# A change to a kernel

A Trainium2 kernel in raw Bass. Each change is traced through the code before it is run; then its result is given, and at the end why.

## The kernel

This version passes the check below. Parts that the changes do not touch are left out, as marked.

~~~python
import math
from contextlib import ExitStack
import concourse.bass as bass
from concourse import mybir
F32 = mybir.dt.float32
F32R = mybir.dt.float32r
I32 = mybir.dt.int32
ACT = mybir.ActivationFunctionType
ALU = mybir.AluOpType
AX = mybir.AxisListType
P = 128
EPS = 1e-5
GATE_FLOOR = 0.25
def adaln_block(nc, x, w1, w2t, b2, mask, u1, v1, u2, v2, b1_main, b1_tail, b2f, ct, wmod, out):
    NB, TOK, D = x.shape
    FB = D // P
    TT = TOK // P
    R = u1.shape[1]
    RB = R // P
    INTER = u2.shape[0]
    IB = -(-INTER // P)
    HALF = 512
    NH = D // HALF
    width = [min(P, INTER - P * i) for i in range(IB)]
    assert width[-1] == P // 2 and TOK == HALF and IB % 2 == 0 and NB % 2 == 0 and RB == 2
    REACH = 70
    def band_cols(s):
        return max(0, P * s - REACH), min(D, P * (s + 1) + REACH)
    off_band = []
    for s in range(FB):
        lo_c, hi_c = band_cols(s)
        for a, e in ((0, lo_c), (hi_c, D)):
# ... lines 33 to 38 stand in the diff
    x_tiles = x.rearrange("b (n p) d -> b n p d", p=P)
    out_tiles = out.rearrange("b (n p) d -> b n p d", p=P)
    x2_dram = nc.dram_tensor("x2_dram", [NB, TOK, D], F32, kind="Internal").ap()
    x2_tiles = x2_dram.rearrange("b (n p) d -> b n p d", p=P)
    pt_dram = nc.dram_tensor("pt_dram", [NB, P, 2, RB, TOK], F32, kind="Internal").ap()
    ga_dram = nc.dram_tensor("ga_dram", [NB, 1, D], F32, kind="Internal").ap()
    gb_dram = nc.dram_tensor("gb_dram", [NB, 1, D], F32, kind="Internal").ap()
    gbb2_dram = nc.dram_tensor("gbb2_dram", [NB, 1, D], F32, kind="Internal").ap()
    with ExitStack() as ctx:
        def sem(name):
            return ctx.enter_context(nc.semaphore(name))
        bank = ctx.enter_context(nc.psum_tensor("bank", [P, 8, HALF], F32))
        def nbytes(shape):
            return -(-math.prod(shape[1:]) * 4 // 32) * 32
        def tiles_from(at, *tiles):
            made = []
            for name, shape, *dt in tiles:
                made.append(nc.alloc_sbuf_tensor_at(name, shape, dt[0] if dt else F32, offset=at))
                at += nbytes(shape)
            return made, at
        RING = 12
        B1_AT = 1152
        LOW = B1_AT + nbytes([P, IB, 2])
        RAW_AT = LOW + 2 * nbytes([P, RB, 2 * INTER])
        PT_AT = RAW_AT + nbytes([P, TT, D])
        U2_AT = PT_AT + nbytes([P, TT, D])
        (b1_sb,), _ = tiles_from(B1_AT, ("b1_sb", [P, IB, 2]))
        (attn_hi, attn_lo), LENT_AT = tiles_from(
# ... lines 67 to 84 stand in the diff
        b2f_rows = c_pad[0:FB * NB].rearrange("p k c -> p (k c)")[:, 0:P]
        gbb2_rows = b2f_rows
        (xs0, xs2, nrm, pt_st), WM_AT = tiles_from(
# ... lines 88 to 93 stand in the diff
        (u1_lo,), _ = tiles_from(WM_AT, ("u1_lo", [P, FB, R], F32R))
        (h_hi, h_lo), RING_END = tiles_from(
            RING_AT, ("h_hi", [P, RING, TOK], F32R), ("h_lo", [P, RING, TOK], F32R))
        (w2t_sb, wm_first), _ = tiles_from(RING_AT, ("w2t_sb", [P, FB, D]), ("wm_first", [P, FB, HALF]))
        (bn1, minus_half, minus_one, eps, tick, rstd), SBUF_END = tiles_from(
            RING_END, ("bn1", [P, TT, 2, 6]), ("minus_half", [P, TT]), ("minus_one", [P, TT]),
            ("eps", [P, TT]), ("tick", [P, 1]), ("rstd", [P, NT, TT]))
        (v1_hi, v1_lo, x2t, pt, u2_hi, u2_lo, v2_hi, v2_lo, act, act_hi, act_lo, z_hi, z_lo, v2g, gb_bc,
         gbb2_bc), _ = tiles_from(
            LOW, ("v1_hi", [P, RB, 2 * INTER], F32R), ("v1_lo", [P, RB, 2 * INTER], F32R), ("x2t", [P, TT, D]),
            ("pt", [P, 2, 2, RB, TOK], F32R), ("u2_hi", [P, IB, R], F32R), ("u2_lo", [P, IB, R], F32R),
            ("v2_hi", [P, RB, D], F32R), ("v2_lo", [P, RB, D], F32R), ("act", [P, 2, TOK]),
            ("act_hi", [P, 4, TOK], F32R), ("act_lo", [P, 4, TOK], F32R), ("z_hi", [P, RB, TOK], F32R),
            ("z_lo", [P, RB, TOK], F32R), ("v2g", [P, RB, D]), ("gb_bc", [P, D]), ("gbb2_bc", [P, D]))
        (raw,), _ = tiles_from(RAW_AT, ("raw", [P, 3, RB * HALF]))
# ... lines 109 to 122 left out
        attn_hi_ready = sem("attn_hi_ready")
# ... lines 124 to 138 left out
        ga_first = sem("ga_first")
# ... lines 140 to 144 left out
        pick_made = sem("pick_made")
        beta_zeroed = sem("beta_zeroed")
        beta_mm = sem("beta_mm")
        beta_hi_ready = sem("beta_hi_ready")
        beta_lo_ready = sem("beta_lo_ready")
        beta2_mm = sem("beta2_mm")
# ... lines 151 to 156 stand in the diff
        xs_in = [[sem(f"xs_in{p}{n}") for n in range(TT)] for p in range(2)]
        x2_out = [sem(f"x2_out{n}") for n in range(TT)]
        bn1_done = sem("bn1_done")
        mv1_ready = sem("mv1_ready")
        ve_ready = sem("ve_ready")
# ... lines 162 to 166 left out
        hi_ready = sem("hi_ready")
        lo_ready = sem("lo_ready")
        y_done = sem("y_done")
        gelu_done = sem("gelu_done")
        g_ready = sem("g_ready")
# ... lines 172 to 205 left out
        GH = FB * NB // 2
# ... lines 207 to 253 left out
        for q, (a, e) in enumerate(GROUPS):
            for name, base, at in (("gate", 0, 0), ("up", INTER, UP)):
                whole = (e - a) // P * P
# ... lines 257 to 262 left out
            full, rest = (e - a) // P, (e - a) % P
# ... lines 264 to 266 left out
            if rest:
                for r in range(RB):
                    cols, rows = slice(r * P, (r + 1) * P), slice(r * rest, (r + 1) * rest)
# ... lines 270 to 276 left out
        def raw_part(slot, part):
            _, rows, blocks, n, off, _, _ = part
            if isinstance(rows, int):
                rows = slice(0, rows)
            return raw[rows, slot, off:off + blocks * n].rearrange("p (k n) -> p k n", k=blocks)
        raw_count = []
        seen = [0, 0, 0]
# ... lines 284 to 294 left out
        def _(sp):
            def tile_in_xs(t, n):
                ready, _ = source_in(t, n)
# ... lines 298 to 302 left out
            sp.dma_start(b2_sb[:], b2[:, :]).then_inc(const_in, 16)
# ... lines 304 to 309 left out
            for k in range(FB):
                rows = slice(k * P, (k + 1) * P)
                sp.dma_start(w1_sb[:, k, :], w1[rows, :]).then_inc(w_in[k], 16)
                sp.dma_start(w2t_sb[:, k, :], w2t[rows, :]).then_inc(w_in[k], 16)
# ... lines 314 to 337 left out
            for k in range(FB):
                sp.dma_start(ga_dram[:, 0, k * P:(k + 1) * P], gate_rows[k * NB:(k + 1) * NB, :]).then_inc(ga_out, 16)
            sp.wait_ge(ga_out, 16 * FB)
            def gates_a_in(b, h):
                sp.wait_ge(g_ready, (b - 1) * 8 + h * TT + TT)
                cols = slice(h * HALF, (h + 1) * HALF)
                sp.dma_start(ga_bc[:, cols], ga_dram[b, :, cols].broadcast_to([P, HALF])).then_inc(ga_in[h], 16)
# ... lines 345 to 354 left out
            def raw_load(m):
                if m >= 3:
                    sp.wait_ge(w_ready, m - 2)
                for part in pieces[m]:
                    sp.dma_start(raw_part(m % 3, part), part[0]).then_inc(raw_in[m % 3], 16)
# ... lines 360 to 391 left out
            for b in range(NB):
                if b + 3 < NB:
                    next_x2(NB + b + 3)
                if b == 0:
                    sp.wait_ge(y_done, FB * NB)
# ... lines 397 to 400 left out
                if b == 1:
                    sp.wait_ge(gb_ready, 1)
                    for k in range(FB):
                        sp.dma_start(gb_dram[:, 0, k * P:(k + 1) * P], gate_rows[k * NB:(k + 1) * NB, :]).then_inc(gb_out, 16)
# ... lines 405 to 408 left out
                if b == NB - 2:
                    sp.wait_ge(n_ready, NT * 8)
# ... lines 411 to 420 left out
            def gates_in(b):
# ... lines 422 to 424 left out
                sp.dma_start(gb_bc[:], gb_dram[b].broadcast_to([P, D])).then_inc(gb_in, 16)
                if not at_start(b):
                    sp.wait_ge(x2_biased, b * 8)
                sp.dma_start(gbb2_bc[:], gbb2_dram[b].broadcast_to([P, D])).then_inc(gbb2_in, 16)
# ... lines 429 to 458 left out
        def _(pe):
# ... lines 460 to 468 left out
            for k in range(FB):
                pe.wait_ge(w_in[k], 32)
                if k == FB - 1:
                    pe.wait_ge(flag_known, 1)
                    dense = nc.tensor.value_load(dense_flag[0:1, 0:1].bitcast(I32))
# ... lines 474 to 479 left out
            def mod_product(q):
                pe.wait_ge(wm_in[WM_PLACE[q]], 16 * len(before(q)) + 16)
                if q < 2:
                    pe.wait_ge(masked_ready, q + 1)
                elif q < 4:
                    pe.wait_ge(mod_read, q - 1)
# ... lines 486 to 492 stand in the diff
                    j = k % 4
                    last = nc.tensor.matmul(bank[32 * j:32 * j + 32, mod_bank(q), :], c_pad[:, k, :],
                                            wm_chunk(q)[:, k, :], start=(k < 4), stop=(k >= 4),
                                            skip_group_check=True)
# ... lines 497 to 500 left out
            def mod_turn(q):
                pe.wait_ge(mod_rows_ready, q + 1)
                for j in range(4):
                    cols = slice(j * P, (j + 1) * P)
                    last = nc.tensor.transpose(bank[:, mod_bank(q), cols], mod_rows[:, q % 2, cols], ident[:])
                last.then_inc(mod_turned, 1)
            def turn(t, k):
                i = t * FB + k
                if k % 4 == 0:
                    pe.wait_ge(n_ready, t * 8 + k + 4)
# ... lines 511 to 517 stand in the diff
                    last = nc.tensor.transpose(bank[:, turn_bank(i), n * P:(n + 1) * P],
                                               nrm[:, n, k * P:(k + 1) * P], ident[:])
                last.then_inc(turned, 1)
            def shift_product(v, acc, w_hi, w_lo, s, start, stop):
                nc.tensor.matmul(acc, sh_hi[:, v, s, :], w_hi, start=start, stop=False, skip_group_check=True)
                nc.tensor.matmul(acc, sh_hi[:, v, s, :], w_lo, start=False, stop=False, skip_group_check=True)
                return nc.tensor.matmul(acc, sh_lo[:, v, s, :], w_hi, start=False, stop=stop, skip_group_check=True)
            def attn_shift(s, a, e, start, stop):
                h = a // HALF
                return shift_product(0, bank[0:NB, 6 + h, a - h * HALF:e - h * HALF], attn_hi[:, s, a:e],
                                     attn_lo[:, s, a:e], s, start, stop)
            def beta_first_half():
# ... lines 530 to 533 left out
                for part in near[0][:-1]:
                    attn_shift(*part, part == near[0][0], False)
                bias_rows(0)
            def beta_product(h, whole):
                if h == 0:
                    pe.wait_ge(sh_lo_ready, 2)
                else:
                    pe.wait_ge(mod_read, 4)
                    for part in near[1][:-1]:
                        attn_shift(*part, part == near[1][0], False)
                    bias_rows(1)
                if whole:
                    if h == 0:
                        pe.wait_ge(dn_lo, len(off_band))
                    for part in far[h]:
                        attn_shift(*part, False, False)
                attn_shift(*near[h][-1], False, True).then_inc(beta_mm, 1)
            def bias_rows(h):
                for k in range(h * FB // 2, (h + 1) * FB // 2):
                    cols = slice(k % 4 * P, (k % 4 + 1) * P)
                    nc.tensor.matmul(bank[0:NB, 6 + h, cols], b2_sb[:, k:k + 1].to_broadcast([P, NB]), ident[:],
                                     start=False, stop=False, skip_group_check=True)
# ... lines 556 to 563 left out
            def beta2_turn():
                pe.wait_ge(beta2_row_ready, 1)
                for r in range(RB):
                    last = nc.tensor.transpose(bank[:, 7, R + r * NB:R + (r + 1) * NB],
                                               beta2_row[:, 0, r * P:(r + 1) * P], ident[0:NB, 0:NB])
                last.then_inc(beta2_turned, 1)
            def gate_turn(at, turned_sem):
                nc.tensor.transpose(bank[0:FB * NB, at, 0:P], gate_feat[:].rearrange("p k b -> p (k b)"),
                                    ident[:]).then_inc(turned_sem, 1)
            def first_gates_turn(h):
                pe.wait_ge(mod_placed, 5 + h)
                pe.wait_ge(beta_lo_ready, h + 1)
                nc.tensor.transpose(bank[0:GH, 6 + h, 0:P],
                                    gate_feat[:, h * FB // 2:(h + 1) * FB // 2, :].rearrange("p k b -> p (k b)"),
                                    ident[:]).then_inc(ga_turned, 1)
            def first_gates(h):
                rows = (h + 1) * GH
                pe.wait_ge(ga_rows_ready, h + 1)
                for j in range(4):
                    k = 4 * h + j
                    last = nc.tensor.matmul(bank[:, 6 + h, j * P:(j + 1) * P],
                                            ident[0:rows, k * NB:k * NB + 1].to_broadcast([rows, P]),
# ... lines 586 to 591 stand in the diff
                    pe.wait_ge(gelu_done, b * 8 + u - TT + 1)
                for part in near[h][first:last]:
                    s, a, e = part
                    if n == 0:
                        pe.wait_ge(lo_ready, b * FB + s + 1)
                        if b == 0 and h == 0:
                            pe.wait_ge(attn_lo_ready, BAND_ORDER.index(s) + 1)
                    y_part(b, u, part, part == near[h][0])
            def y_end(b, u, whole):
                n, h = u % TT, u // TT
                if whole:
                    pe.wait_ge(lo_ready, b * FB + FB)
                    if b == 0:
# ... lines 605 to 615 stand in the diff
                y_end(b, u, whole)
            def y_part(b, u, part, start):
                s, a, e = part
# ... lines 619 to 625 stand in the diff
                t = NB + b
                pe.wait_ge(lo_ready, t * FB + k + 1)
                if k == 0:
                    if b < 2:
                        pe.wait_ge(gelu_done, FB * NB - 2 + 2 * b)
                    else:
                        pe.wait_ge(pt_lo_ready, b * 2 - 2)
                slot = (t * FB + k) % RING
                for r in range(RB):
                    cols = slice(r * P, (r + 1) * P)
                    last = three(bank[:, p_bank(b, r), :], u1_hi[:, k, cols], u1_lo[:, k, cols],
                                 h_hi[:, slot, :], h_lo[:, slot, :], k == 0, k == FB - 1)
                last.then_inc(p_step, 1)
            def first_parts(at):
                for u in range(TT):
                    y_near(0, u, at, at + 1)
            def first_batch(whole):
                pe.wait_ge(masked_ready, FB)
                if whole:
                    for n, (s, a, e) in enumerate(off_band):
# ... lines 646 to 648 left out
                    pe.wait_ge(dn_masked, len(off_band))
# ... lines 650 to 671 left out
                beta_product(0, whole)
                mod_product(5)
                mod_turn(4)
                for u in range(TT):
                    y_end(0, u, whole)
                first_gates_turn(0)
                beta_product(1, whole)
                first_gates(0)
                mod_turn(5)
                y(0, 4, whole)
                first_gates_turn(1)
                y(0, 5, whole)
                first_gates(1)
# ... lines 685 to 691 stand in the diff
                q = 5 + b
                turn(b, 4)
                turn(b, 5)
                y_near(b, 0, 0, 4)
# ... lines 696 to 698 left out
                y_end(b, 0, whole)
                y(b, 1, whole)
# ... lines 701 to 703 left out
                y(b, 2, whole)
                if q < NCHUNK:
                    mod_product(q)
                y(b, 3, whole)
                turn(b + 1, 0)
                y(b, 4, whole)
# ... lines 710 to 712 left out
                y(b, 5, whole)
                turn(b + 1, 2)
                y(b, 6, whole)
# ... lines 716 to 718 left out
                y(b, 7, whole)
# ... lines 720 to 768 left out
            def z_product(b, q, j):
# ... lines 770 to 773 left out
                if at_start(b, j == 0):
                    pe.wait_ge(lo_ready, NT * FB)
# ... lines 776 to 786 left out
                else:
                    terms = ((u2_hi, act_hi), (u2_hi, act_lo), (u2_lo, act_hi))
                    for t, (weight, moving) in enumerate(terms):
                        for r in range(RB):
                            rows = slice(r * w, (r + 1) * w)
# ... lines 792 to 795 left out
            def out_product(b):
# ... lines 797 to 802 left out
                for m in range(TT * NH):
# ... lines 804 to 806 left out
                    toks, cols = slice(n * P, (n + 1) * P), slice(h * HALF, (h + 1) * HALF)
# ... lines 808 to 844 left out
        def _(ae):
            ae.wait_ge(const_in, 32)
            ae.wait_ge(zero_made, 1)
            nc.scalar.activation(c_pad[:, :, 0:NB], c_sb[:], ACT.Silu).then_inc(c_ready, 1)
            def norm(t, c, n):
# ... lines 850 to 854 left out
                nc.scalar.activation(nrm[:, n, cols], source(t)[:, n, cols], ACT.Identity, scale=rstd[:, t, n:n + 1],
                                     bias=shift[:, t, n:n + 1]).then_inc(n_ready, 1)
# ... lines 857 to 859 left out
            for n, s in enumerate(BAND_ORDER):
                a, e = band_cols(s)
                ae.wait_ge(masked_ready, n + 1)
                nc.scalar.activation(attn_hi[:, s, a:e], masked[:, s, a:e],
                                     ACT.Copy).then_inc(attn_hi_ready, 1)
            ae.wait_ge(flag_known, 1)
            dense = nc.scalar.value_load(dense_flag[0:1, 0:1].bitcast(I32))
            with nc.scalar.If(dense != 0):
                for n, (s, a, e) in enumerate(off_band):
                    ae.wait_ge(dn_masked, n + 1)
                    nc.scalar.activation(attn_hi[:, s, a:e], masked[:, s, a:e],
                                         ACT.Copy).then_inc(dn_hi, 1)
            def shift_hi(v, part):
                blocks = slice(part * FB // 2, (part + 1) * FB // 2)
                ae.wait_ge(mod_placed, (3, 9)[v] + part)
                nc.scalar.activation(sh_hi[:, v, blocks], sh[:, v, blocks], ACT.Copy).then_inc(sh_hi_ready, 1)
            def hi(t, k):
                i = t * FB + k
                if t == 0 and k == 0:
                    ae.wait_ge(mod_placed, 1)
                    ae.wait_ge(dense_past, 1)
                elif t == 0 and k == 4:
                    ae.wait_ge(mod_placed, 2)
                elif t == NB and k == 0:
                    ae.wait_ge(mod_placed, 8)
                ae.wait_ge(turned, i + 1)
                old = i - RING
                if 0 <= old < NB * FB:
                    ae.wait_ge(y_done, old // FB * 8 + 8)
                elif old >= NB * FB:
                    ae.wait_ge(p_step, old - NB * FB + 1)
                col = (SCALE1 if t < NB else SCALE2) + k
                nc.scalar.activation(h_hi[:, i % RING, :], bank[:, turn_bank(i), :], ACT.Copy,
                                     scale=table[:, t % NB, col:col + 1]).then_inc(hi_ready, 1)
            def gelu(b, u):
                ae.wait_ge(y_done, b * 8 + u + 1)
# ... lines 896 to 900 left out
            def beta_hi(h):
                ae.wait_ge(beta_mm, h + 1)
                if h == 0:
                    ae.wait_ge(beta_zeroed, 1)
                nc.scalar.activation(beta[0:NB, h * HALF:(h + 1) * HALF], bank[0:NB, 6 + h, :],
                                     ACT.Copy).then_inc(beta_hi_ready, 1)
            def first_gates(h):
# ... lines 908 to 913 stand in the diff
                nc.scalar.activation(u1_hi[:, k, :], u1_raw[:, k, :], ACT.Copy).then_inc(u1_hi_ready, 1)
            def pt_hi(b):
                ae.wait_ge(p_step, b * FB + FB)
                if b == 0:
# ... lines 918 to 921 left out
                for r in range(RB):
                    nc.scalar.activation(pt_st[:, 0, r, :], bank[:, p_bank(b, r), :], ACT.Identity,
                                         bias=table[:, b, BETA2 + r:BETA2 + r + 1]).then_inc(pt_hi_ready, 1)
            def weight_hi(m):
                if m == piece_of["u2", 0] - 1:
                    ae.wait_ge(turned, NT * FB)
# ... lines 928 to 930 left out
                for part in pieces[m]:
                    nc.scalar.activation(part[5], raw_part(m % 3, part), ACT.Copy).then_inc(w_hi_ready, 1)
            EARLY = 5
            for k in range(5):
                hi(0, k)
            shift_hi(0, 0)
            hi(0, 5)
            hi(0, 6)
            shift_hi(0, 1)
            hi(0, 7)
# ... lines 941 to 950 left out
            norm(1, 1, 0)
            norm(1, 1, 1)
            hi(1, 0)
            norm(1, 1, 2)
# ... lines 955 to 967 stand in the diff
                gelu(b, 0)
# ... lines 969 to 975 stand in the diff
                split(1)
# ... lines 977 to 982 stand in the diff
                    gelu(b, TT + k)
                    if k == 0:
                        split(3)
            for b in range(NB):
                t = NB + b
                if b == 0:
                    hi(t, 4)
                if b < NB - 1:
                    norm(t + 1, 0, 0)
                if b > 0:
                    hi(t, 4)
# ... lines 994 to 997 left out
                hi(t, 5)
                if b < NB - 1:
                    norm(t + 1, 0, 2)
                hi(t, 6)
                if b < NB - 1:
                    norm(t + 1, 0, 3)
                hi(t, 7)
                if b < NB - 1:
                    for k in range(2):
                        hi(t + 1, k)
                        norm(t + 1, 1, 2 * k)
                        norm(t + 1, 1, 2 * k + 1)
                    hi(t + 1, 2)
                    hi(t + 1, 3)
# ... lines 1012 to 1026 left out
            def act_hi_part(b, q, j):
# ... lines 1028 to 1034 left out
                nc.scalar.activation(act_hi[0:w, slot, :], act[0:w, j % 2, :], ACT.Copy).then_inc(act_hi_ready, 1)
            def v2_hi_part(b, part):
                r, cols = V2_PARTS[part]
                ae.wait_ge(v2_gated, b * 4 + part + 1)
                if part == 0 and not at_start(b):
                    ae.wait_ge(o_mm, b * 8)
                nc.scalar.activation(v2_hi[:, r, cols], v2g[:, r, cols], ACT.Copy).then_inc(v2_hi_ready, 1)
            def batch(b, q, last):
# ... lines 1043 to 1058 left out
                for r in range(RB):
                    if last and r == RB - 1:
                        ae.wait_ge(z_step, b * IB + IB)
                    nc.scalar.activation(z_hi[:, r, :], bank[:, 4 + r, :], ACT.Copy).then_inc(z_hi_ready, 1)
# ... lines 1063 to 1069 left out
        def _(dve):
            steps = [0]
            def link(ins):
                steps[0] += 1
                ins.then_inc(dve_step, 1)
                dve.wait_ge(dve_step, steps[0])
            def stats(t, n):
# ... lines 1077 to 1079 left out
                for h in range(NH):
                    nc.vector.bn_stats(bn1[:, n, h, :], source(t)[:, n, h * HALF:(h + 1) * HALF])\
                        .then_inc(bn1_done, 1)
            def aggregate(t):
                dve.wait_ge(bn1_done, t * 8 + 8)
                nc.vector.memset(tick[:], 0.0)
                for n in range(TT):
                    nc.vector.bn_aggr(mv[:, t, n, :], bn1[:, n, :, :].rearrange("p h s -> p (h s)"))\
                        .then_inc(mv1_ready, 1)
            def add(b, u):
                n, cols = u % TT, slice(u // TT * HALF, (u // TT + 1) * HALF)
                dve.wait_ge(g_ready, b * 8 + u + 1)
                nc.vector.tensor_tensor(xs[b % 3][:, n, cols], g[:, n, :], xs[b % 3][:, n, cols],
                                        ALU.add).then_inc(x2_dve, 1)
            for n in range(TT):
                stats(0, n)
            aggregate(0)
            for n, (s, a, e) in enumerate(off_band):
# ... lines 1098 to 1103 stand in the diff
                                        ALU.mult).then_inc(ready, 1)
            def attn_rest(s, a, e, ready):
                nc.vector.tensor_tensor(attn_lo[:, s, a:e], masked[:, s, a:e], attn_hi[:, s, a:e],
                                        ALU.subtract).then_inc(ready, 1)
            def band_rest(n):
                dve.wait_ge(attn_hi_ready, n + 1)
# ... lines 1110 to 1115 left out
            for n, s in enumerate(BAND_ORDER):
# ... lines 1117 to 1123 left out
            dense = nc.vector.value_load(dense_flag[0:1, 0:1].bitcast(I32))
            with nc.vector.If(dense != 0):
                for n, (s, a, e) in enumerate(off_band):
# ... lines 1127 to 1131 left out
            def clamp_gate(dst):
                v = mod_sum[:]
                nc.vector.tensor_scalar(gate_sign[:], v, 0.0, 2.0, ALU.is_ge, ALU.mult)
                link(nc.vector.scalar_tensor_tensor(gate_size[:], v, -1.0, v, ALU.mult, ALU.max))
                link(nc.vector.tensor_scalar(gate_big[:], gate_size[:], GATE_FLOOR, None, ALU.max))
                return nc.vector.scalar_tensor_tensor(dst, gate_sign[:], -1.0, gate_big[:], ALU.add, ALU.mult)
            def mod_place(q):
# ... lines 1139 to 1143 left out
                nc.vector.tensor_reduce(mod_sum[:], parts, AX.X, ALU.add).then_inc(mod_read, 1)
# ... lines 1145 to 1157 left out
            def shift_lo(v, part):
                blocks = slice(part * FB // 2, (part + 1) * FB // 2)
                dve.wait_ge(sh_hi_ready, 2 * v + part + 1)
                nc.vector.tensor_tensor(sh_lo[:, v, blocks], sh[:, v, blocks], sh_hi[:, v, blocks],
                                        ALU.subtract).then_inc(sh_lo_ready, 1)
            def beta_lo(h):
                dve.wait_ge(beta_hi_ready, h + 1)
                cols = slice(h * HALF, (h + 1) * HALF)
                nc.vector.tensor_tensor(beta[BETA_LO:BETA_LO + NB, cols], bank[0:NB, 6 + h, :], beta[0:NB, cols],
                                        ALU.subtract).then_inc(beta_lo_ready, 1)
# ... lines 1168 to 1180 left out
            def lo(t, k):
                i = t * FB + k
                dve.wait_ge(hi_ready, i + 1)
                col = (SCALE1 if t < NB else SCALE2) + k
# ... lines 1185 to 1187 left out
            def pt_lo(b):
                for r in range(RB):
                    dve.wait_ge(pt_hi_ready, b * 2 + 1 + r)
                    nc.vector.scalar_tensor_tensor(pt_st[:, 1, r, :], bank[:, p_bank(b, r), :],
                                                   table[:, b, BETA2 + r:BETA2 + r + 1], pt_st[:, 0, r, :],
                                                   ALU.add, ALU.subtract).then_inc(pt_lo_ready, 1)
# ... lines 1194 to 1244 left out
            for b in range(1, NB):
# ... lines 1246 to 1257 left out
                elif b == NB - 1:
                    dve.wait_ge(ga_out, 16 * FB)
                    dve.wait_ge(gb_turned, 1)
                    nc.vector.tensor_copy(gate_rows[:], bank[0:FB * NB, 7, 0:P]).then_inc(gb_ready, 1)
# ... lines 1262 to 1279 left out
            nc.vector.tensor_tensor(gbb2_rows, gate_rows[:], b2f_rows, ALU.mult).then_inc(gbb2_ready, 1)
# ... lines 1281 to 1308 left out
            def multiply(b, q, j):
# ... lines 1310 to 1318 left out
                nc.vector.scalar_tensor_tensor(act[0:w, j % 2, :], up, b1_sb[0:w, i, 1:2],
                                               act[0:w, j % 2, :], ALU.add, ALU.mult).then_inc(act_done, 1)
# ... lines 1321 to 1329 left out
            def batch(b, q, last):
# ... lines 1331 to 1340 left out
                for m in range(TT * NH):
# ... lines 1342 to 1345 left out
                    if last and m == TT * NH - 1:
                        for c in range(0, HALF, HALF // 2):
                            piece = x2t[:, n, h * HALF + c:h * HALF + c + HALF // 2]
                            nc.vector.tensor_tensor(piece, bank[:, 6 + m % 2, c:c + HALF // 2], piece,
                                                    ALU.add).then_inc(out_ready, 1)
                    else:
                        nc.vector.tensor_tensor(half, bank[:, 6 + m % 2, :], half, ALU.add).then_inc(out_ready, 1)
# ... lines 1353 to 1365 left out
        def _(pool):
            nc.gpsimd.memset(c_pad[:], 0.0).then_inc(zero_made, 1)
            nc.gpsimd.memset(ident[:], 0.0).then_inc(zero_made, 1)
            nc.gpsimd.memset(minus_half[:], -0.5).then_inc(zero_made, 1)
            nc.gpsimd.memset(eps[:], EPS).then_inc(zero_made, 1)
            nc.gpsimd.memset(pick_raw[:], 0.0).then_inc(zero_made, 1)
            nc.gpsimd.memset(minus_one[:], -1.0).then_inc(zero_made, 1)
            pool.wait_ge(zero_made, 6)
            nc.gpsimd.affine_select(out=ident[:], in_=ident[:], compare_op=ALU.not_equal, fill=1.0, base=0,
                                    pattern=[[-1, P]], channel_multiplier=1).then_inc(consts_made, 1)
            def rstd_and_shift(t):
                pool.wait_ge(mv1_ready, t * 4 + 4)
                nc.gpsimd.tensor_tensor(shift[:, t, :], mv[:, t, :, 0], minus_one[:], ALU.mult).then_inc(minus_ready, 1)
                nc.gpsimd.tensor_tensor(rstd[:, t, :], mv[:, t, :, 1], eps[:], ALU.add).then_inc(ve_ready, 1)
# ... lines 1380 to 1383 left out
                nc.gpsimd.tensor_tensor(shift[:, t, :], shift[:, t, :], rstd[:, t, :],
                                        ALU.mult).then_inc(shift_ready, 1)
            def gated(b, u):
                n, h = u % TT, u // TT
                cols = slice(h * HALF, (h + 1) * HALF)
                pool.wait_ge(gelu_done, b * 8 + u + 1)
                if n == 0:
                    if b == 0:
                        pool.wait_ge(ga_first, h + 1)
                    else:
                        pool.wait_ge(ga_in[h], b * 16)
                nc.gpsimd.tensor_tensor(g[:, n, :], g[:, n, :], ga_bc[:, cols], ALU.mult).then_inc(g_ready, 1)
                if not on_vector(b, u):
                    pool.wait_ge(g_ready, b * 8 + u + 1)
# ... lines 1398 to 1416 stand in the diff
                for n, part in enumerate(pieces[m]):
                    pool.wait_ge(w_hi_ready, sum(len(p) for p in pieces[:m]) + n + 1)
                    if not isinstance(part[1], int) and part[1].start:
                        pool.wait_ge(w_ready, m)
                        pool.wait_ge(half_lo_ready, n)
                    last = nc.gpsimd.tensor_tensor(part[6], raw_part(m % 3, part), part[5], ALU.subtract)
# ... lines 1423 to 1434 left out
            for t in range(NB + 2, NT):
# ... lines 1436 to 1438 left out
            def gate_v2(b):
                pool.wait_ge(v2_in, b * 16 + 16)
                pool.wait_ge(gb_in, b * 16 + 16)
                for part, (r, cols) in enumerate(V2_PARTS):
                    nc.gpsimd.tensor_tensor(v2g[:, r, cols], v2g[:, r, cols], gb_bc[:, cols],
                                            ALU.mult).then_inc(v2_gated, 1)
            def v2_lo_parts(b):
                for part, (r, cols) in enumerate(V2_PARTS):
                    pool.wait_ge(v2_hi_ready, b * 4 + part + 1)
                    nc.gpsimd.tensor_tensor(v2_lo[:, r, cols], v2g[:, r, cols], v2_hi[:, r, cols],
                                            ALU.subtract).then_inc(v2_lo_ready, 1)
            def bias_x2(b):
                pool.wait_ge(gbb2_in, b * 16 + 16)
                for m in range(TT * NH):
# ... lines 1453 to 1456 left out
                    nc.gpsimd.tensor_tensor(half, gbb2_bc[:, h * HALF:(h + 1) * HALF], half,
                                            ALU.add).then_inc(x2_biased, 1)
# ... lines 1459 to 1463 left out
def kernel(**inputs):
# ... lines 1465 to 1471 left out
    whole = inter // P * P
# ... lines 1473 to 1499 left out
~~~

## The check

Each version is built for the chip and then run in the instruction-level simulator with its race detector on. The run must end, and the outputs must be finite and agree with the reference within bounds. A version can fail by a data race, a semaphore race, a deadlock, NaN or inf, wrong values, a read of memory that it has not written, or a refusal by the build. The simulator fills memory that was never written with NaN and refuses most reads of bytes that still belong to an earlier tile. The race detector takes semaphore waits and drains, with what follows from them, as order. Queue order serves between TensorE's matmuls and transposes, except in the row-tile case below; on another engine it does not order a compute instruction's write after an earlier compute instruction's read, whatever the distance. It also counts as data races, when nothing orders them, two engines on one PSUM bank and 32-partition quadrant, reads included; two matmuls from different row tiles of one tiling mode into one bank and quadrant; and two Pool instructions in which different Q7 cores both read or both write the same 16 partitions, the cores being counted from each operand's start partition. A wait on an engine's compute instruction covers its earlier compute instructions. Most reads of SBUF or PSUM bytes last written under another tensor's name are refused, padding included.

## Change 1, to the kernel above

~~~diff
--- before.py
+++ after.py
@@ -33,6 +33,9 @@
             while a < e:
                 off_band.append((s, a, min(a + HALF, e)))
                 a = min(a + HALF, e)
+    KEPT, SPARE = 96, 32
+    CORNERS = [(FB // 2, HALF - REACH, HALF, slice(KEPT, P)), (FB // 2 - 1, HALF, HALF + REACH, slice(0, SPARE))]
+    assert REACH <= KEPT and SPARE == P - KEPT
     SCALE1, SCALE2, BETA2 = 0, FB, 2 * FB
     NCOL = 2 * FB + RB
     BETA_LO = 32
@@ -67,18 +70,18 @@
             LOW, ("attn_hi", [P, FB, D], F32R), ("attn_lo", [P, FB, D], F32R))
         (mask_sb, masked), _ = tiles_from(LOW, ("mask_sb", [P, FB, D]), ("masked", [P, FB, D]))
         off_junk = masked[:, 0, 0:HALF]
-        (xs1, g, ga_bc, beta), MISC1_AT = tiles_from(
-            LENT_AT, ("xs1", [P, TT, D]), ("g", [P, TT, HALF]), ("ga_bc", [P, D]), ("beta", [P, D], F32R))
+        (xs1, g, ga_bc, fold), MISC1_AT = tiles_from(
+            LENT_AT, ("xs1", [P, TT, D]), ("g", [P, TT, HALF]), ("ga_bc", [P, D]), ("fold", [P, NH, HALF], F32R))
         (w1_sb,), _ = tiles_from(LENT_AT, ("w1_sb", [P, FB, D]))
         (sh, sh_hi, sh_lo, off_any, off_max, dense_flag, gate_sign, gate_size), MISC1_END = tiles_from(
             MISC1_AT, ("sh", [P, 2, FB, NB]), ("sh_hi", [P, 2, FB, NB], F32R), ("sh_lo", [P, 2, FB, NB], F32R),
-            ("off_any", [P, len(off_band)]), ("off_max", [P, 1]), ("dense_flag", [P, 1]),
+            ("off_any", [P, len(off_band) + len(CORNERS)]), ("off_max", [P, 1]), ("dense_flag", [P, 1]),
             ("gate_sign", [P, 4, NB]), ("gate_size", [P, 4, NB]))
         NT = 2 * NB
-        (ident, table, c_pad, gate_rows, mod_sum, gate_big, b2_sb, pick_raw, pick, mv, shift), C_AT = tiles_from(
+        (ident, table, c_pad, gate_rows, mod_sum, gate_big, b2_sb, pick_raw, pick, both, mv, shift), C_AT = tiles_from(
             RAW_AT + 3 * nbytes([P, RB * HALF]), ("ident", [P, P]), ("table", [P, NB, NCOL]), ("c_pad", [P, FB, 32]),
             ("gate_rows", [FB * NB, P]), ("mod_sum", [P, 4, NB]), ("gate_big", [P, 4, NB]), ("b2_sb", [P, FB]),
-            ("pick_raw", [P, NB]), ("pick", [P, NB], F32R), ("mv", [P, NT, TT, 2]), ("shift", [P, NT, TT]))
+            ("pick_raw", [P, NB]), ("pick", [P, NB], F32R), ("both", [P, 2 * NB], F32R), ("mv", [P, NT, TT, 2]), ("shift", [P, NT, TT]))
         (gate_feat,), MISC2_END = tiles_from(C_AT, ("gate_feat", [P, FB, NB]))
         (c_sb,), _ = tiles_from(C_AT, ("c_sb", [P, FB, NB]))
         assert MISC1_END <= RAW_AT + 3 * nbytes([P, RB * HALF]) and MISC2_END <= PT_AT
@@ -88,6 +91,9 @@
             PT_AT, ("xs0", [P, TT, D]), ("xs2", [P, TT, D]), ("nrm", [P, TT, D]), ("pt_st", [P, 2, RB, TOK], F32R))
         xs = [xs0, xs1, xs2]
         beta2_row = pt_st[0:NB, 1].bitcast(F32)
+        PT_HALF = PT_AT + nbytes([P, 3, TT, D]) + nbytes([P, RB, TOK])
+        (beta,), _ = tiles_from(PT_HALF, ("beta", [P, D], F32R))
+        (corner,), _ = tiles_from(PT_HALF, ("corner", [P, RB, TOK], F32R))
         mod_rows = pt_st[:, 0].bitcast(F32)
         (wm_sb,), RING_AT = tiles_from(WM_AT, ("wm_sb", [P, FB, HALF]))
         (u1_raw, u1_hi), _ = tiles_from(WM_AT, ("u1_raw", [P, FB, R]), ("u1_hi", [P, FB, R], F32R))
@@ -151,6 +157,10 @@
         beta2_row_ready = sem("beta2_row_ready")
         beta2_turned = sem("beta2_turned")
         table_ready = sem("table_ready")
+        fold_made = sem("fold_made")
+        fold_turned = sem("fold_turned")
+        fold_ready = sem("fold_ready")
+        corner_ready = [sem("corner_ready0"), sem("corner_ready1")]
         u1_in = sem("u1_in")
         u1_hi_ready = sem("u1_hi_ready")
         u1_ready = sem("u1_ready")
@@ -486,7 +496,7 @@
                 elif q < 6:
                     pe.wait_ge(lo_ready, FB - 5 + q)
                 elif q == 6:
-                    pe.wait_ge(ga_first, 2)
+                    pe.wait_ge(fold_ready, 2)
                 else:
                     pe.wait_ge(mod_read, q)
                 for k in range(FB):
@@ -511,7 +521,7 @@
                 if turn_before(i) is not None:
                     pe.wait_ge(lo_ready, turn_before(i) + 1)
                 elif turn_bank(i) == 6:
-                    pe.wait_ge(ga_first, 1)
+                    pe.wait_ge(fold_ready, 1)
                 if t == 1 and k < 2:
                     pe.wait_ge(mod_read, 5 + k)
                 for n in range(TT):
@@ -586,6 +596,12 @@
                                             gate_rows[0:rows, :], start=(j == 0), stop=(j == 3),
                                             skip_group_check=True)
                 last.then_inc(ga_spread, 1)
+            def fold_turn(h):
+                pe.wait_ge(beta_lo_ready, h + 1)
+                pe.wait_ge(ga_first, h + 1)
+                rows = BETA_LO + NB
+                nc.tensor.matmul(bank[0:2 * NB, 6 + h, :], both[0:rows, :], beta[0:rows, h * HALF:(h + 1) * HALF],
+                                 start=True, stop=True).then_inc(fold_turned, 1)
             def y_near(b, u, first=0, last=None):
                 n, h = u % TT, u // TT
                 if first == 0 and b * 8 + u >= TT:
@@ -605,11 +621,25 @@
                         pe.wait_ge(dn_lo, len(off_band))
                     for part in far[h]:
                         y_part(b, u, part, False)
-                if b == 0 and n == 0:
-                    pe.wait_ge(pick_made, 3)
-                    pe.wait_ge(beta_lo_ready, h + 1)
-                nc.tensor.matmul(bank[:, n, :], pick[:, b:b + 1].to_broadcast([P, P]),
-                                 beta[:, h * HALF:(h + 1) * HALF], start=False, stop=True,
+                if b == 0:
+                    if n == 0:
+                        pe.wait_ge(pick_made, 7)
+                        pe.wait_ge(beta_lo_ready, h + 1)
+                    nc.tensor.matmul(bank[:, n, :], pick[:, b:b + 1].to_broadcast([P, P]),
+                                     beta[:, h * HALF:(h + 1) * HALF], start=False, stop=True,
+                                     skip_group_check=True).then_inc(y_done, 1)
+                    return
+                toks = slice(n * P, (n + 1) * P)
+                if whole:
+                    s, a, e, rest = CORNERS[h]
+                    nc.tensor.matmul(bank[:, n, a - h * HALF:e - h * HALF], h_hi[rest, (b * FB + s) % RING, toks],
+                                     attn_hi[rest, s, a:e], start=False, stop=False, skip_group_check=True)
+                if n == 0:
+                    pe.wait_ge(corner_ready[h], (2 + h) * b)
+                    if b == 1:
+                        pe.wait_ge(fold_made, 4)
+                        pe.wait_ge(fold_ready, h + 1)
+                nc.tensor.matmul(bank[:, n, :], corner[:, h, toks], fold[:, h, :], start=False, stop=True,
                                  skip_group_check=True).then_inc(y_done, 1)
             def y(b, u, whole):
                 y_near(b, u)
@@ -619,7 +649,10 @@
                 n, h = u % TT, u // TT
                 slot, toks = (b * FB + s) % RING, slice(n * P, (n + 1) * P)
                 acc = bank[:, n, a - h * HALF:e - h * HALF]
-                for i, (moving, weight) in enumerate(((h_hi, attn_hi), (h_hi, attn_lo), (h_lo, attn_hi))):
+                terms = [(h_hi, attn_hi), (h_hi, attn_lo), (h_lo, attn_hi)]
+                if b > 0 and part == CORNERS[h][:3]:
+                    del terms[0]
+                for i, (moving, weight) in enumerate(terms):
                     nc.tensor.matmul(acc, moving[:, slot, toks], weight[:, s, a:e], start=start and i == 0,
                                      stop=False, skip_group_check=True)
             def p_product(b, k):
@@ -685,7 +718,9 @@
                 y(0, 6, whole)
                 turn(1, 0)
                 turn(1, 1)
+                fold_turn(0)
                 y(0, 7, whole)
+                fold_turn(1)
                 turn(1, 2)
                 turn(1, 3)
             def attention(b, whole):
@@ -908,6 +943,26 @@
                 ae.wait_ge(ga_spread, h + 1)
                 nc.scalar.activation(ga_bc[:, h * HALF:(h + 1) * HALF], bank[:, 6 + h, :],
                                      ACT.Copy).then_inc(ga_first, 1)
+            def fold_rows(h):
+                ae.wait_ge(fold_turned, h + 1)
+                ae.wait_ge(fold_made, 4)
+                rows = slice(KEPT, KEPT + 2 * NB) if h == 0 else slice(0, 2 * NB)
+                nc.scalar.activation(fold[rows, h, :], bank[0:2 * NB, 6 + h, :], ACT.Copy).then_inc(fold_ready, 1)
+            def corner_pick(b, h):
+                ae.wait_ge(y_done, (b - 1) * 8 + (h + 1) * TT)
+                if b == 1:
+                    ae.wait_ge(fold_turned, h + 1)
+                    ae.wait_ge(pick_made, 7)
+                rows = CORNERS[h][3]
+                nc.scalar.activation(corner[rows, h, :], pick[rows, b:b + 1].to_broadcast([SPARE, TOK]),
+                                     ACT.Copy).then_inc(corner_ready[h], 1)
+            def corner_rows(b, h):
+                i = b * FB + CORNERS[h][0]
+                ae.wait_ge(hi_ready, i + 1)
+                ae.wait_ge(y_done, (b - 1) * 8 + (h + 1) * TT)
+                for rows in ((slice(0, KEPT),), (slice(SPARE, 2 * SPARE), slice(2 * SPARE, P)))[h]:
+                    nc.scalar.activation(corner[rows, h, :], h_hi[rows, i % RING, :],
+                                         ACT.Copy).then_inc(corner_ready[h], 1)
             def u1_part(c):
                 k = slice(2 * c, 2 * c + 2)
                 ae.wait_ge(u1_in, 16)
@@ -955,13 +1010,18 @@
             hi(1, 1)
             norm(1, 1, 3)
             gelu(0, 6)
+            fold_rows(0)
             hi(1, 2)
             hi(1, 3)
+            fold_rows(1)
+            corner_pick(1, 0)
             gelu(0, 7)
             for b in range(1, NB):
                 hi(b, 4)
-                for k in range(5, FB):
-                    hi(b, k)
+                hi(b, 5)
+                corner_rows(b, 0)
+                hi(b, 6)
+                hi(b, 7)
                 if b == 5:
                     shift_hi(1, 0)
                     shift_hi(1, 1)
@@ -969,7 +1029,9 @@
                 split = (lambda c: u1_part(c)) if b == NB - 1 else (lambda c: None)
                 norm(b + 1, 0, 0)
                 split(0)
+                corner_pick(b, 1)
                 gelu(b, 1)
+                corner_rows(b, 1)
                 norm(b + 1, 0, 1)
                 norm(b + 1, 0, 2)
                 gelu(b, 2)
@@ -977,6 +1039,8 @@
                 norm(b + 1, 0, 3)
                 gelu(b, 3)
                 split(2)
+                if b < NB - 1:
+                    corner_pick(b + 1, 0)
                 for k in range(4):
                     hi(b + 1, k)
                     norm(b + 1, 1, k)
@@ -1098,6 +1162,11 @@
                 dve.wait_ge(mask_in[2 * s // FB], 16)
                 link(nc.vector.tensor_scalar(off_junk[:, 0:e - a], mask_sb[:, s, a:e], 0.0, 0.0, ALU.not_equal,
                                              ALU.max, accum_out=off_any[:, n:n + 1]))
+            link(nc.vector.memset(off_any[:, len(off_band):], 0.0))
+            for n, (s, a, e, rest) in enumerate(CORNERS):
+                col = len(off_band) + n
+                link(nc.vector.tensor_scalar(off_junk[rest, 0:e - a], mask_sb[rest, s, a:e], 0.0, 0.0, ALU.not_equal,
+                                             ALU.max, accum_out=off_any[rest, col:col + 1]))
             nc.vector.tensor_reduce(off_max[:], off_any[:], AX.X, ALU.max).then_inc(off_known, 1)
             def mask_product(src_bank, s, a, e, ready):
                 nc.vector.tensor_tensor(masked[:, s, a:e], bank[:, src_bank, 0:e - a], mask_sb[:, s, a:e],
@@ -1398,19 +1467,35 @@
                     nc.gpsimd.tensor_tensor(xs[b % 3][:, n, cols], g[:, n, :], xs[b % 3][:, n, cols],
                                             ALU.add).then_inc(x2_pool, 1)
             pool.wait_ge(consts_made, 1)
-            nc.gpsimd.tensor_copy(pick_raw[0:NB, :], ident[0:NB, 0:NB]).then_inc(pick_made, 1)
-            pool.wait_ge(pick_made, 1)
+            for at in (0, KEPT):
+                rows = slice(at, at + 2 * NB)
+                nc.gpsimd.tensor_tensor(pick_raw[rows, :], ident[rows, at:at + NB], ident[rows, at + NB:at + 2 * NB],
+                                        ALU.add).then_inc(pick_made, 1)
             nc.gpsimd.tensor_copy(pick_raw[BETA_LO:BETA_LO + NB, :],
                                   ident[BETA_LO:BETA_LO + NB, BETA_LO:BETA_LO + NB]).then_inc(pick_made, 1)
-            pool.wait_ge(pick_made, 2)
+            pool.wait_ge(pick_made, 3)
+            nc.gpsimd.memset(both[:].bitcast(F32), 0.0).then_inc(pick_made, 1)
+            pool.wait_ge(pick_made, 4)
+            nc.gpsimd.tensor_copy(both[0:NB, :], ident[0:NB, 0:2 * NB]).then_inc(pick_made, 1)
+            nc.gpsimd.tensor_copy(both[BETA_LO:BETA_LO + NB, :],
+                                  ident[BETA_LO:BETA_LO + NB, BETA_LO - NB:BETA_LO + NB]).then_inc(pick_made, 1)
+            pool.wait_ge(pick_made, 6)
             nc.gpsimd.tensor_copy(pick[:], pick_raw[:]).then_inc(pick_made, 1)
+            nc.gpsimd.memset(beta[:].bitcast(F32), 0.0).then_inc(beta_zeroed, 1)
             rstd_and_shift(0)
             pool.wait_ge(off_known, 1)
             nc.gpsimd.partition_all_reduce(dense_flag[:], off_max[:], P, bass.bass_isa.ReduceOp.max)\
                 .then_inc(flag_known, 1)
             pool.wait_ge(dense_past, 1)
             pool.wait_ge(attn_mm, FB)
-            nc.gpsimd.memset(beta[:].bitcast(F32), 0.0).then_inc(beta_zeroed, 1)
+            nc.gpsimd.memset(fold[:].bitcast(F32), 0.0).then_inc(fold_made, 1)
+            pool.wait_ge(attn_hi_ready, FB)
+            for k, (h, rows) in enumerate(((0, slice(0, KEPT)), (1, slice(SPARE, 2 * SPARE)), (1, slice(2 * SPARE, P)))):
+                s, a, e, _ = CORNERS[h]
+                pool.wait_ge(fold_made, k + 1)
+                nc.gpsimd.tensor_copy(fold[rows, h, a - h * HALF:e - h * HALF],
+                                      attn_hi[rows, s, a:e]).then_inc(fold_made, 1)
+            pool.wait_ge(fold_made, 4)
             def weight_lo(m):
                 if m == piece_of["u2", 2] - 1:
                     pool.wait_ge(pt_out, 16 * NB)
~~~

### Trace

1. Hunks in order.
   - `CORNERS` (s=4, cols 442–511, rows 96–127; s=3, cols 512–581, rows 0–31).
   - `beta` leaves its place at `LENT_AT`; `fold` takes it. `off_any` gains 2 columns; `both` is added.
   - `beta` and `corner` alias the second half of `pt_st`.
   - Semaphores `fold_made`, `fold_turned`, `fold_ready` and `corner_ready` are added.
   - `mod_product(6)` and bank-6 turns wait on `fold_ready`.
   - PE gets `fold_turn`, a new `y_end`, and one term fewer in `y_part`.
   - ACT gets `fold_rows`, `corner_pick`, `corner_rows` and their call places.
   - DVE gets corner flags. Pool gets new picks, an early `beta` memset and the `fold` build.

2. Space. D=1024 and FB=8. NB is not printed; mod chunks and `b == 5` suggest 8. The region after `raw` is 16384−12288 = 4096 bytes. It holds ident 512, table 576, c_pad 1024, gate_rows 512, mod_sum 128, gate_big 128, b2_sb 32, pick_raw 32, pick 32, both 64, mv 512, shift 256, gate_feat 256: 4064, so `MISC2_END <= PT_AT` holds at NB=8. `off_band` counts 2+3+3+2+2+3+3+2 = 20, or 80 bytes padded to 96; 22 columns are 88 bytes, also 96. MISC1 does not grow. `fold` is 4096 bytes, as `beta` was.

3. Is the algebra right? Block s=4 rows 96–127 are global rows 608–639; the closest of columns 442–511 is 97 away, outside REACH 70. Block s=3 rows 384–415 against columns 512–581 gives 97 as well. For b>0 the hi×hi term of that part is deleted. Rows 0–95 (h=0) or 32–127 (h=1) come back through `corner` × `fold`, and the spare rows carry beta. If the mask is nonzero there, the two new `off_any` columns raise the flag and `whole` adds `h_hi[rest] × attn_hi[rest]`. Those columns are memset on all partitions, linked, then accumulated on 32 partitions from 96 and 0, so the reduction reads written bytes. The construction of `near` is left out. The bands split at 512 give exactly (4,442,512) and (3,512,582), provided the parts are tuples.

4. Picks. Rows 0–15 and 96–111 get ident[·, at:at+8] + ident[·, at+8:at+16], one-hot in row mod 8. Rows 32–39 get the identity. For b=0 the extra ones meet beta rows 8–15 and 96–111, which are zero from the memset. `pick_made`: 2, 3, memset 4, copies 6, `pick` 7; both consumers wait for 7. `both` maps row i to column i and row 32+i to column 8+i, because ident[32:40, 24:40] has its ones in the right half. Thus `fold_turn` puts hi in rows 0–7 and lo in 8–15, matching the pick.

5. Pool core rule. Partial writes starting at 96 or 32 are served by cores counted from their start. The `pick_raw` memset is behind `zero_made` 6; the three partial writes are on disjoint partitions; the `both` memset sits between waits 3 and 4; the copies end before wait 6. The `fold` copies start at 0, 32 and 64, each behind `fold_made` k+1, with a final wait of 4. No unordered pair with different cores remains.

6. `beta` bytes. Does the early memset hit a live buffer? `w1_sb`, `masked` and the misc tiles all end at or below PT_AT, while the w2t/wm tiles are at WM_AT and RING_AT beyond. `mod_rows` is the other half of `pt_st`. `beta_hi(0)` waits `beta_zeroed`, and `beta_lo` follows by `beta_hi_ready`.

7. `beta` to `corner`. `corner_pick(1,0)` waits `y_done` 4 and `fold_turned` 1, the two PE readers of columns 0–511. `corner_pick(1,1)` waits 8 and 2. `corner_rows` follow on ACT behind those waits. Before each `corner` matmul all 128 partitions are written: 96–127 plus 0–95, or 0–31 plus 32–63 plus 64–127. The split at 64 also keeps operand starts legal.

8. Counts. h=0 gets 2 increments per batch, h=1 gets 3; PE waits `(2 + h) * b`. At b=1: 2 and 3; b=4: 8 and 12; b=7: 14 and 21. `corner_pick(b+1,0)` waits `y_done` b·8+4, after all h=0 readers; at b=7 it is skipped.

9. WAR on ACT itself: `corner_rows` reads an `h_hi` slot that `hi(i+12)` rewrites on the same engine, where queue order does not count. `hi` waits `y_done` old//8·8+8. Those y products follow PE's `corner_ready` wait, which follows the read. The chain closes it.

10. PSUM and deadlock. `fold_turn(h)` waits `ga_first` h+1, so bank 6+h has been read by ACT, and `beta_lo_ready`, so DVE's `beta_lo(h)` is finished there. Could turn(1,0) or turn(1,1) wait on `fold_ready` before `fold_turn(0)` is issued? `turn_bank` is left out. The waits `mod_read` 5 and 6 put those turns in the banks of mod products 4 and 5. Mod product 5 and turn 4 are issued while beta occupies bank 6, so the two are in neither that bank nor a bank-6 turn. The first bank-6 turn is then turn(1,2) at the earliest, after both fold turns. ACT calls `fold_rows(0)` before `hi(1,2)`. `fold_rows(1)` needs `fold_turn(1)`, behind y(0,7), which needs `gelu_done` 4, not gelu(0,7). `fold_made` 4 needs `attn_hi_ready` 8, raised earlier by ACT. There is no cycle.

11. The bulk loop: y_end(b,0) needs hi(b,4) and `corner_rows(b,0)`, which ACT issues before gelu(b,0). y(b,4) needs `corner_rows(b,1)`, issued after gelu(b,1), whose product is earlier on PE. This progresses for b=1, 4 and 7.

12. Row tiles. The dense corner matmul has K=32 at row 96 (h=0) or row 0 (h=1), both into bank n. Between them y_near waits `gelu_done` b·8+u−3, which follows the former `y_done`, so they are ordered. The neighbours have K=128, another tiling mode. The Trainium skill's TensorE page lists start partitions 0/32/64/96 as row tile positions, so 96 is legal.

13. `beta2_row` shares partitions 0–7 of `corner`, h=0. Its writer is left out. Beta2 needs all of `u1_hi`, and `split(3)` runs after gelu(7,4), which waits for y(7,4); all h=0 corner reads are over then. By the Trainium skill, matmuls complete in program order. `pt_lo` follows `p_step`, after every y.

14. The next overwriters of `fold` are `raw` loads, after SP's `y_done` FB·NB, as for the earlier reads there. ACT's new reads of `pick` precede that through `corner_ready`.

15. No printed line fails. The riskiest access is `corner` over bytes of `beta`, closed by `ae.wait_ge(fold_turned, h + 1)` with the `y_done` wait. Hidden bank maps, the form of `near` and the beta2 placement leave some doubt; the forecast is a pass.

Verdict before the run: it passes the check (chance of passing: 77 in 100).

### Result

The version passed the check.

## Why change 1 passed

A near version failed with a data race:

~~~text
RaceCondition: Serialization hazard (Pool instruction with Q7 core 0 reading SBUF partitions 64-79 then Pool instruction with Q7 core 4 reading SBUF partitions 64-79): the earlier instruction is Pool instruction #30 and engine Pool is only synchronized with Pool instructions through #29 when the current instruction issues; two Q7 cores both reading, or both writing, the same 16 SBUF partitions at the same time can corrupt data and hang the Pool engine (seen on trn2 hardware). Make the Pool engine wait for the earlier instruction's completion before it issues the current one.
Earlier instruction:
[cut]
~~~

From that version to this one:

~~~diff
--- before.py
+++ after.py
@@ -1496,4 +1496,5 @@
                 nc.gpsimd.tensor_copy(fold[rows, h, a - h * HALF:e - h * HALF],
                                       attn_hi[rows, s, a:e]).then_inc(fold_made, 1)
+            pool.wait_ge(fold_made, 4)
             def weight_lo(m):
                 if m == piece_of["u2", 2] - 1:
~~~

The place most easily broken is the Pool `fold` build. Its last trip, k=2, is a `tensor_copy` over `slice(2 * SPARE, P)`, partitions 64 to 127. Cores are counted from the operand's start partition, so core 0 serves 64–79, which core 4 serves in any full-height Pool instruction. The loop's own waits reach only `fold_made` 3, which covers the memset and the first two copies. The third copy makes the count 4, and `pool.wait_ge(fold_made, 4)` holds Pool until it has finished.

The near version lacks exactly that line. Its message reports core 0 and then core 4 reading 64–79, with Pool synchronized through #29 while #30 is open. #30 is the third copy reading `attn_hi`: it starts at 64, and it is the one Pool instruction that the added wait covers beyond the loop's own waits. The later reader is not named; likely it is the next start-0 Pool operation, in left-out code.

The same waits on `fold_made` 4 in PE and ACT order those engines only, not Pool's next issue. The deciding rule comes from the message: two Pool instructions in which different Q7 cores both read the same 16 partitions must be separated by a wait or an explicit drain on Pool. The GPSIMD page agrees that consecutive Pool instructions are no barrier between cores. The simulator pass alone settles nothing about the chip.

The trace in hindsight. Step 5 decided it: it took the partial-height copies at 0, 32 and 64, gave each its wait of k+1, and named the "final wait of 4" that the near version lacks. The counts recompute: 4064 bytes, 20 off-band parts, `corner_ready` 2 and 3 per batch, `fold_made` 4. Step 10's bank order rested on the left-out `turn_bank`; step 13's placement of beta2 and step 14's raw loads also rested on left-out lines. The pass settles those doubts for the simulated run only.

To carry over. When a change adds Pool instructions whose operands start above partition 0, check that Pool itself waits for the last of them before its next full-height instruction; waits on the same semaphore by PE or ACT do not do this.
